# A change to a kernel

A Trainium2 kernel in Tile for eight cores. Each change is traced through the code before it is run; then its result is given, and at the end why.

## The inputs

From the reference program:

~~~python
kernel_name = 'mk_hybrid_d1_jaxref_r8_71bbf6'
~~~

The reference program's inputs, by name, type and shape, before any split over the cores:

~~~text
L0_attn_a_in_features: bfloat16 [8, 512, 128]
L0_attn_a_w_q: bfloat16 [1024, 128]
L0_attn_a_w_k: bfloat16 [1024, 128]
L0_attn_a_w_v: bfloat16 [1024, 128]
L0_attn_a_w_o: bfloat16 [128, 1024]
L0_attn_b_Wq: bfloat16 [16, 128, 64]
L0_attn_b_Wk: bfloat16 [16, 128, 64]
L0_attn_b_Wv: bfloat16 [16, 128, 64]
L0_attn_b_Wo: bfloat16 [1024, 128]
L0_attn_b_gamma: bfloat16 [128]
L0_attn_b_beta: bfloat16 [128]
L0_ffn_Win: bfloat16 [128, 64]
L0_ffn_bin_: bfloat16 [64]
L0_ffn_W1: bfloat16 [64, 16]
L0_ffn_b1: bfloat16 [64, 16]
L0_ffn_W2: bfloat16 [64, 16]
L0_ffn_b2: bfloat16 [64]
L0_ffn_Wout: bfloat16 [64, 128]
L0_ffn_bout: bfloat16 [128]
~~~

## The kernel

This version passes the check below.

~~~python
from concourse import bass, mybir
F32 = mybir.dt.float32
BF16 = mybir.dt.bfloat16
ACT = mybir.ActivationFunctionType
ALU = mybir.AluOpType
def input_shard_spec():
    return {"L0_attn_a_in_features": (("core_a", "core_b", "hbm"), None, None)}
def kernel(tc, ins, outs):
    nc = tc.nc
    x_in = ins["L0_attn_a_in_features"]
    out = outs[0]
    with (
        tc.sbuf_pool(name="const", bufs=1) as cp,
        tc.sbuf_pool(name="work", bufs=1) as wp,
        tc.psum_pool(name="ps", bufs=1) as pp,
    ):
        def mm_tile(shape, dt=F32, name="mm"):
            return pp.tile(shape, dt, tag="mm", bufs=2, name=name)
        x0 = cp.tile([128, 4, 128], BF16, name="x0")
        nc.sync.dma_start(out=x0[:], in_=x_in[0].rearrange("(t p) d -> p t d", p=128))
        wqa = cp.tile([128, 8, 128], BF16, name="wqa")
        wka = cp.tile([128, 8, 128], BF16, name="wka")
        wva = cp.tile([128, 8, 128], BF16, name="wva")
        woa = cp.tile([128, 1024], BF16, name="woa")
        nc.scalar.dma_start(out=wqa[:], in_=ins["L0_attn_a_w_q"][:, :].rearrange("(p c) i -> p c i", p=128))
        nc.sync.dma_start(out=wka[:], in_=ins["L0_attn_a_w_k"][:, :].rearrange("(p c) i -> p c i", p=128))
        nc.scalar.dma_start(out=wva[:], in_=ins["L0_attn_a_w_v"][:, :].rearrange("(p c) i -> p c i", p=128))
        nc.sync.dma_start(out=woa[:], in_=ins["L0_attn_a_w_o"][:, :])
        wqb = cp.tile([128, 16, 64], BF16, name="wqb")
        wkb = cp.tile([128, 16, 64], BF16, name="wkb")
        wvb = cp.tile([128, 16, 64], BF16, name="wvb")
        wob = cp.tile([128, 8, 128], BF16, name="wob")
        win = cp.tile([128, 2, 64], BF16, name="win")
        binf = cp.tile([128, 1], BF16, name="binf")
        w1 = cp.tile([128, 8], BF16, name="w1")
        b1 = cp.tile([128, 8], BF16, name="b1")
        w2 = cp.tile([128, 8], BF16, name="w2")
        w2f = cp.tile([64, 16], BF16, name="w2f")
        b1f = cp.tile([64, 16], BF16, name="b1f")
        b2 = cp.tile([64, 1], BF16, name="b2")
        wout = cp.tile([128, 128], BF16, name="wout")
        woutb = cp.tile([65, 128], BF16, name="woutb")
        gam = cp.tile([128, 128], BF16, name="gam")
        bet = cp.tile([128, 128], BF16, name="bet")
        i = ins
        g = nc.gpsimd
        for k in range(2):
            nc.scalar.dma_start(out=win[:, k, :], in_=i["L0_ffn_Win"][:, :])
            hs = slice(64 * k, 64 * k + 64)
            nc.scalar.dma_start(out=wout[hs, :], in_=i["L0_ffn_Wout"][:, :])
            nc.scalar.dma_start(out=w1[hs, :], in_=i["L0_ffn_W1"][:, 8 * k : 8 * k + 8])
            nc.scalar.dma_start(out=b1[hs, :], in_=i["L0_ffn_b1"][:, 8 * k : 8 * k + 8])
            nc.scalar.dma_start(out=w2[hs, :], in_=i["L0_ffn_W2"][:, 8 * k : 8 * k + 8])
            nc.scalar.dma_start(out=binf[hs, :], in_=i["L0_ffn_bin_"][:].unsqueeze(1))
        nc.sync.dma_start(out=w2f[:], in_=i["L0_ffn_W2"][:, :])
        nc.sync.dma_start(out=b1f[:], in_=i["L0_ffn_b1"][:, :])
        nc.sync.dma_start(out=b2[:], in_=i["L0_ffn_b2"][:].unsqueeze(1))
        nc.sync.dma_start(out=woutb[0:64, :], in_=i["L0_ffn_Wout"][:, :])
        nc.sync.dma_start(out=woutb[64:65, :], in_=i["L0_ffn_bout"][:].unsqueeze(0))
        nc.sync.dma_start(out=wqb[:], in_=i["L0_attn_b_Wq"][:, :, :].rearrange("h d e -> d h e"))
        nc.sync.dma_start(out=wkb[:], in_=i["L0_attn_b_Wk"][:, :, :].rearrange("h d e -> d h e"))
        nc.sync.dma_start(out=wvb[:], in_=i["L0_attn_b_Wv"][:, :, :].rearrange("h d e -> d h e"))
        nc.sync.dma_start(out=wob[:], in_=i["L0_attn_b_Wo"][:, :].rearrange("(c p) d -> p c d", p=128))
        nc.sync.dma_start(out=gam[:], in_=i["L0_attn_b_gamma"][:].partition_broadcast(128))
        nc.sync.dma_start(out=bet[:], in_=i["L0_attn_b_beta"][:].partition_broadcast(128))
        ident = cp.tile([128, 128], BF16, name="ident")
        nc.vector.memset(ident[:], 1.0)
        g.affine_select(ident[:], ident[:], pattern=[[1, 128]], compare_op=ALU.is_equal, fill=0.0, base=0, channel_multiplier=-1)
        mhalf = cp.tile([128, 4], F32, name="mhalf")
        nc.vector.memset(mhalf[:], -0.5)
        def rstd_of(var, eps, n, name):
            ve = wp.tile([128, n], F32, name=f"ve_{name}")
            rs = wp.tile([128, n], F32, name=f"rs_{name}")
            nc.vector.tensor_scalar_add(ve[:], var, eps)
            g.tensor_tensor(rs[:], ve[:], mhalf[:, :n], ALU.pow)
            return rs
        def layernorm_T(x, ts, xnT, name, xn_keep=None):
            n = len(ts)
            st = wp.tile([128, n, 6], F32, name=f"st_{name}")
            mv = wp.tile([128, n, 2], F32, name=f"mv_{name}")
            for j, t in enumerate(ts):
                nc.vector.bn_stats(st[:, j, :], x[:, t, :])
                nc.vector.bn_aggr(mv[:, j, :], st[:, j, :])
            rs = rstd_of(mv[:, :, 1], 1e-5, n, name)
            xn = xn_keep if xn_keep is not None else wp.tile([128, 4, 128], BF16, name=f"xn_{name}")
            for j, t in enumerate(ts):
                nc.vector.tensor_scalar(xn[:, t, :], x[:, t, :], mv[:, j, 0:1], rs[:, j : j + 1], ALU.subtract, ALU.mult)
            pt = mm_tile([128, n, 128], BF16, name=f"pt_{name}")
            for j, t in enumerate(ts):
                nc.tensor.transpose(pt[:, j, :], xn[:, t, :], ident[:])
            nc.any.tensor_copy(xnT[:, ts[0] * 128 : (ts[-1] + 1) * 128].rearrange("p (t q) -> p t q", q=128), pt[:])
            return xn
        amat = cp.tile([128, 128], BF16, name="amat")
        bmat = cp.tile([128, 128], BF16, name="bmat")
        pa = mm_tile([128, 128], name="pa")
        for c in range(8):
            nc.tensor.matmul(pa[:], lhsT=wqa[:, c, :], rhs=wka[:, c, :], start=c == 0, stop=c == 7)
        nc.any.tensor_copy(amat[:], pa[:])
        woT = cp.tile([128, 8, 128], BF16, name="woT")
        pw = mm_tile([128, 8, 128], BF16, name="pw")
        wov = woa[:].rearrange("o (p c) -> o p c", c=8)
        for c in range(8):
            nc.tensor.transpose(pw[:, c, :], wov[:, :, c], ident[:])
        nc.any.tensor_copy(woT[:], pw[:])
        pb = mm_tile([128, 128], name="pb")
        for c in range(8):
            nc.tensor.matmul(pb[:], lhsT=wva[:, c, :], rhs=woT[:, c, :], start=c == 0, stop=c == 7)
        nc.any.tensor_copy(bmat[:], pb[:])
        xnT1 = cp.tile([128, 512], BF16, name="xnT1")
        layernorm_T(x0, [0, 1, 2, 3], xnT1, "l1")
        tq = cp.tile([128, 512], BF16, name="tq")
        ptq = mm_tile([128, 512], name="ptq")
        nc.tensor.matmul(ptq[:], lhsT=amat[:], rhs=xnT1[:], start=True, stop=True)
        nc.any.tensor_copy(tq[:], ptq[:])
        vb = cp.tile([128, 4, 132], BF16, name="vb")
        nc.vector.memset(vb[:, :, 128:129], 1.0)
        pvb = mm_tile([128, 4, 128], name="pvb")
        for t in range(4):
            nc.tensor.matmul(pvb[:, t, :], lhsT=xnT1[:, t * 128 : t * 128 + 128], rhs=bmat[:], start=True, stop=True)
        nc.any.tensor_copy(vb[:, :, 0:128], pvb[:])
        x1 = cp.tile([128, 4, 128], F32, name="x1")
        lsum = cp.tile([128, 68], F32, name="lsum")
        pe_tiles = []
        for kt in range(4):
            w = 512 - kt * 128
            ps = pp.tile([128, 1024], F32, tag="S", bufs=2, name="s_a")
            nc.tensor.matmul(ps[:, :w], lhsT=xnT1[:, kt * 128 : kt * 128 + 128], rhs=tq[:, kt * 128 :], start=True, stop=True)
            pe = wp.tile([128, w], BF16, name=f"pa_{kt}")
            nc.scalar.activation(pe[:], ps[:, :w], ACT.Exp, scale=1.0 / 32.0)
            g.affine_select(pe[:, 0:128], pe[:, 0:128], pattern=[[1, 128]], compare_op=ALU.is_ge, fill=0.0, base=0, channel_multiplier=-1)
            pe_tiles.append(pe)
        for t in range(4):
            po = pp.tile([128, 455], F32, tag="pv", bufs=2, name="po_a")
            for kt in range(t + 1):
                nc.tensor.matmul(po[:, 0:129], lhsT=pe_tiles[kt][:, (t - kt) * 128 : (t - kt) * 128 + 128], rhs=vb[:, kt, 0:129], start=kt == 0, stop=kt == t)
            nc.vector.reciprocal(lsum[:, 64 + t : 65 + t], po[:, 128:129])
            nc.vector.scalar_tensor_tensor(x1[:, t, :], po[:, 0:128], lsum[:, 64 + t : 65 + t], x0[:, t, :], ALU.mult, ALU.add)
        nb1 = cp.tile([128, 8], F32, name="nb1")
        g.tensor_scalar(nb1[:], b1[:], -1.0, None, ALU.mult)
        w1s = cp.tile([128, 8], F32, name="w1s")
        g.tensor_copy(w1s[:], w1[:])
        w2s = cp.tile([128, 8], F32, name="w2s")
        g.tensor_copy(w2s[:], w2[:])
        w2o = cp.tile([128, 8, 128], BF16, name="w2o")
        for c in range(8):
            g.tensor_scalar(w2o[:, c, :], wout[:], w2s[:, c : c + 1], None, ALU.mult)
        tmp16 = cp.tile([64, 16], F32, name="tmp16")
        g.tensor_tensor(tmp16[:], w2f[:], b1f[:], ALU.mult)
        gs = cp.tile([64, 1], F32, name="gs")
        nc.vector.reduce_sum(gs[:], tmp16[:], axis=mybir.AxisListType.X)
        g0 = cp.tile([65, 128], BF16, name="g0")
        nc.vector.memset(g0[:], 1.0)
        nc.vector.tensor_scalar(g0[0:64, :], g0[0:64, :], gs[:], b2[:], ALU.mult, ALU.add) if False else None
        gs2 = cp.tile([64, 1], F32, name="gs2")
        nc.vector.tensor_tensor(gs2[:], gs[:], b2[:], ALU.add)
        nc.vector.tensor_scalar(g0[0:64, :], g0[0:64, :], gs2[:], None, ALU.mult)
        pcb = mm_tile([128, 128], name="pcb")
        nc.tensor.matmul(pcb[:], lhsT=g0[:], rhs=woutb[:], start=True, stop=True)
        cb = cp.tile([128, 128], F32, name="cb")
        nc.any.tensor_copy(cb[:], pcb[:])
        def ffn(x, xnT, ts, dst, name):
            n = len(ts)
            w = n * 128
            cols = slice(ts[0] * 128, ts[0] * 128 + w)
            xc = wp.tile([128, n, 128], F32, name=f"xc_{name}")
            for j, t in enumerate(ts):
                g.tensor_tensor(xc[:, j, :], x[:, t, :], cb[:], ALU.add)
            ps = mm_tile([128, w], name=f"ps_{name}")
            nc.tensor.matmul(ps[:], lhsT=win[:].rearrange("p k m -> p (k m)"), rhs=xnT[:, cols], start=True, stop=True)
            s = wp.tile([128, w], BF16, name=f"s_{name}")
            nc.vector.tensor_scalar(s[:], ps[:], binf[:], None, ALU.add)
            h = wp.tile([128, 8, w], BF16, name=f"h_{name}")
            for c in range(8):
                nc.vector.tensor_scalar(h[:, c, :], s[:], w1s[:, c : c + 1], nb1[:, c : c + 1], ALU.mult, ALU.max)
            po = mm_tile([128, n, 128], name=f"pf_{name}")
            for j in range(n):
                for c in range(8):
                    nc.tensor.matmul(po[:, j, :], lhsT=h[:, c, j * 128 : j * 128 + 128], rhs=w2o[:, c, :], start=c == 0, stop=c == 7)
            nc.vector.tensor_tensor(dst[:, ts[0] : ts[0] + n, :], po[:], xc[:], ALU.add)
        xnT2 = cp.tile([128, 512], BF16, name="xnT2")
        x2 = cp.tile([128, 4, 128], F32, name="x2")
        for hh, ts in enumerate(([0, 1], [2, 3])):
            layernorm_T(x1, ts, xnT2, f"l2_{hh}")
            ffn(x1, xnT2, ts, x2, f"f1_{hh}")
        wqT = cp.tile([128, 8, 128], BF16, name="wqT")
        wkT = cp.tile([128, 8, 128], BF16, name="wkT")
        for src, dst in ((wqb, wqT), (wkb, wkT)):
            pw = mm_tile([128, 8, 128], BF16, name="pwqk")
            for c in range(8):
                nc.tensor.transpose(pw[:, c, :], src[:, 2 * c : 2 * c + 2, :].rearrange("p h e -> p (h e)"), ident[:])
            nc.any.tensor_copy(dst[:], pw[:])
        ah = cp.tile([128, 16, 128], BF16, name="ah")
        for q4 in range(2):
            for par in range(2):
                pah = mm_tile([128, 4, 128], name="pah")
                r = slice(64 * par, 64 * par + 64)
                for c in range(4):
                    nc.tensor.matmul(pah[:, c, :], lhsT=wqT[r, q4 * 4 + c, :], rhs=wkT[r, q4 * 4 + c, :], start=True, stop=True)
                nc.any.tensor_copy(ah[:].rearrange("p (a c b) j -> p a c b j", a=2, b=2)[:, q4, :, par, :], pah[:])
        xn3 = cp.tile([128, 4, 128], BF16, name="xn3")
        xnT3 = cp.tile([128, 512], BF16, name="xnT3")
        va = cp.tile([128, 4, 16, 65], BF16, name="va")
        nc.vector.memset(va[:, :, :, 64:65], 1.0)
        x2b = cp.tile([128, 4, 128], F32, name="x2b")
        x3 = cp.tile([128, 4, 128], F32, name="x3")
        xnT4 = cp.tile([128, 512], BF16, name="xnT4")
        x4 = cp.tile([128, 4, 128], BF16, name="x4")
        PVG = [(0, 6), (6, 11), (11, 16)]
        def attn_b(t):
            layernorm_T(x2, [t], xnT3, f"l3_{t}", xn_keep=xn3)
            g.tensor_tensor(x2b[:, t, :], x2[:, t, :], bet[:], ALU.add)
            qc = slice(t * 128, t * 128 + 128)
            th = wp.tile([128, 16, 128], BF16, name="th", bufs=2)
            for q4 in range(4):
                pth = mm_tile([128, 4, 128], name="pth")
                for c in range(4):
                    nc.tensor.matmul(pth[:, c, :], lhsT=ah[:, q4 * 4 + c, :], rhs=xnT3[:, qc], start=True, stop=True)
                nc.any.tensor_copy(th[:, q4 * 4 : q4 * 4 + 4, :], pth[:])
            for hf in range(2):
                pv = mm_tile([128, 8, 64], name="pvv")
                nc.tensor.matmul(pv[:].rearrange("p h e -> p (h e)"), lhsT=xnT3[:, qc], rhs=wvb[:, hf * 8 : hf * 8 + 8, :].rearrange("p h e -> p (h e)"), start=True, stop=True)
                nc.any.tensor_copy(va[:, t, hf * 8 : hf * 8 + 8, 0:64], pv[:])
            blocks = [(q4, kt) for q4 in range(4) for kt in range(t, -1, -1)]
            pexp = wp.tile([128, 16, 512], BF16, name="pexp", bufs=2)
            loc = {}
            for b0 in range(0, len(blocks), 2):
                ps = pp.tile([128, 1024], F32, tag="S", bufs=2, name="s_b")
                for u in range(2):
                    q4, kt = blocks[b0 + u]
                    loc[(q4, kt)] = b0 + u
                    nc.tensor.matmul(ps[:, u * 512 : u * 512 + 512], lhsT=xnT3[:, kt * 128 : kt * 128 + 128], rhs=th[:, q4 * 4 : q4 * 4 + 4, :].rearrange("p h q -> p (h q)"), start=True, stop=True)
                nc.scalar.activation(pexp[:, b0 : b0 + 2, :].rearrange("p a q -> p (a q)"), ps[:], ACT.Exp, scale=0.125)
                for u in range(2):
                    q4, kt = blocks[b0 + u]
                    if kt == t:
                        dg = pexp[:, b0 + u, :].rearrange("p (h q) -> p h q", q=128)
                        g.affine_select(dg, dg, pattern=[[0, 4], [1, 128]], compare_op=ALU.is_ge, fill=0.0, base=0, channel_multiplier=-1)
            ctx = wp.tile([128, 16, 64], BF16, name="ctx", bufs=2)
            for (h0, h1) in PVG:
                n = h1 - h0
                po = pp.tile([128, 455], F32, tag="pv", bufs=2, name="po_b")
                for h in range(h0, h1):
                    for kt in range(t + 1):
                        nc.tensor.matmul(po[:, (h - h0) * 65 : (h - h0) * 65 + 65], lhsT=pexp[:, loc[(h // 4, kt)], (h % 4) * 128 : (h % 4) * 128 + 128], rhs=va[:, kt, h, :], start=kt == 0, stop=kt == t)
                pv3 = po[:, 0 : n * 65].rearrange("p (h e) -> p h e", e=65)
                rl = lsum[:, t * 16 + h0 : t * 16 + h1]
                nc.vector.reciprocal(rl, pv3[:, :, 64])
                nc.vector.tensor_tensor(ctx[:, h0:h1, :], pv3[:, :, 0:64], rl.unsqueeze(2).to_broadcast([128, n, 64]), ALU.mult)
            ctxT = wp.tile([128, 8, 128], BF16, name="ctxT", bufs=2)
            pct = mm_tile([128, 8, 128], BF16, name="pct")
            for c in range(8):
                nc.tensor.transpose(pct[:, c, :], ctx[:, 2 * c : 2 * c + 2, :].rearrange("p h e -> p (h e)"), ident[:])
            nc.any.tensor_copy(ctxT[:], pct[:])
            py = mm_tile([128, 128], name="py")
            for c in range(8):
                nc.tensor.matmul(py[:], lhsT=ctxT[:, c, :], rhs=wob[:, c, :], start=c == 0, stop=c == 7)
            y = wp.tile([128, 128], F32, name="y", bufs=2)
            nc.vector.tensor_tensor(y[:], py[:], xn3[:, t, :], ALU.add)
            st = wp.tile([128, 6], F32, name="sty", bufs=2)
            mv = wp.tile([128, 2], F32, name="mvy", bufs=2)
            nc.vector.bn_stats(st[:], y[:])
            nc.vector.bn_aggr(mv[:], st[:])
            rs = rstd_of(mv[:, 1:2], 1e-3, 1, f"y{t}")
            yg = wp.tile([128, 128], F32, name="yg", bufs=2)
            nc.vector.scalar_tensor_tensor(yg[:], y[:], mv[:, 0:1], gam[:], ALU.subtract, ALU.mult)
            nc.vector.scalar_tensor_tensor(x3[:, t, :], yg[:], rs[:], x2b[:, t, :], ALU.mult, ALU.add)
            layernorm_T(x3, [t], xnT4, f"l4_{t}")
            ffn(x3, xnT4, [t], x4, f"f2_{t}")
        for t in range(4):
            attn_b(t)
            every = wp.tile([128, 8, 128], BF16, name=f"every{t}")
            mine = x4[:, t, :]
            with tc.collective(replica_groups=[list(range(8))], shared_outs=[every[:]], sems=1) as cc:
                (recv,) = cc.sems
                cc.remote_dma_broadcast_einops(every[:], mine, remote_sem=recv, repeat="R p f -> S p R f")
                cc.wait_inc(recv, 16, acquire=[every[:]])
            nc.sync.dma_start(out=out[:, t * 128 : t * 128 + 128, :].rearrange("b p d -> p b d"), in_=every[:])
~~~

## The check

Each version is built for the chip and then run in the instruction-level simulator with its race detector on. The run must end, and the outputs must be finite and agree with the reference within bounds. A version can fail by a data race, a semaphore race, a deadlock, NaN or inf, wrong values, a read of memory that it has not written, or a refusal by the build. The simulator fills memory that was never written with NaN and refuses most reads of bytes that still belong to an earlier tile. Tile gives a tile its slot at its first write; tiles of one tag take their slots in the order in which the code first writes them, while other ready work may be reordered; a deadlock over slots is found when the kernel is built.

## Change 1, to the kernel above

~~~diff
--- before.py
+++ after.py
@@ -4,7 +4,7 @@
 ACT = mybir.ActivationFunctionType
 ALU = mybir.AluOpType
 def input_shard_spec():
-    return {"L0_attn_a_in_features": (("core_a", "core_b", "hbm"), None, None)}
+    return {}
 def kernel(tc, ins, outs):
     nc = tc.nc
     x_in = ins["L0_attn_a_in_features"]
@@ -16,58 +16,56 @@
     ):
         def mm_tile(shape, dt=F32, name="mm"):
             return pp.tile(shape, dt, tag="mm", bufs=2, name=name)
+        ff = lambda n: ins["L0_ffn_" + n]
+        g = nc.gpsimd
         x0 = cp.tile([128, 4, 128], BF16, name="x0")
-        nc.sync.dma_start(out=x0[:], in_=x_in[0].rearrange("(t p) d -> p t d", p=128))
+        pid = nc.sync.partition_id()
+        nc.sync.dma_start(out=x0[:], in_=x_in[bass.ds(pid, 1), :, :].rearrange("b (t p) d -> p (b t) d", p=128))
         wqa = cp.tile([128, 8, 128], BF16, name="wqa")
         wka = cp.tile([128, 8, 128], BF16, name="wka")
         wva = cp.tile([128, 8, 128], BF16, name="wva")
         woa = cp.tile([128, 1024], BF16, name="woa")
         nc.scalar.dma_start(out=wqa[:], in_=ins["L0_attn_a_w_q"][:, :].rearrange("(p c) i -> p c i", p=128))
         nc.sync.dma_start(out=wka[:], in_=ins["L0_attn_a_w_k"][:, :].rearrange("(p c) i -> p c i", p=128))
-        nc.scalar.dma_start(out=wva[:], in_=ins["L0_attn_a_w_v"][:, :].rearrange("(p c) i -> p c i", p=128))
-        nc.sync.dma_start(out=woa[:], in_=ins["L0_attn_a_w_o"][:, :])
+        nc.scalar.dma_start(out=woa[:], in_=ins["L0_attn_a_w_o"][:, :])
+        nc.sync.dma_start(out=wva[:], in_=ins["L0_attn_a_w_v"][:, :].rearrange("(p c) i -> p c i", p=128))
+        win = cp.tile([128, 2, 64], BF16, name="win")
+        wout = cp.tile([128, 128], BF16, name="wout")
+        w1 = cp.tile([128, 8], BF16, name="w1")
+        b1 = cp.tile([128, 8], BF16, name="b1")
+        w2 = cp.tile([128, 8], BF16, name="w2")
+        binf = cp.tile([128, 1], BF16, name="binf")
+        b2 = cp.tile([128, 1], BF16, name="b2")
+        bout = cp.tile([1, 128], BF16, name="bout")
+        nc.sync.dma_start(out=win[:], in_=ff("Win")[:, :].unsqueeze(1).to_broadcast([128, 2, 64]))
+        for tl, nm in ((w1, "W1"), (b1, "b1"), (w2, "W2")):
+            for k in range(2):
+                g.dma_start(out=tl[64 * k : 64 * k + 64, :], in_=ff(nm)[:, 8 * k : 8 * k + 8])
+        for k in range(2):
+            hs = slice(64 * k, 64 * k + 64)
+            nc.scalar.dma_start(out=wout[hs, :], in_=ff("Wout")[:, :])
+            nc.scalar.dma_start(out=binf[hs, :], in_=ff("bin_")[:].unsqueeze(1))
+            nc.scalar.dma_start(out=b2[hs, :], in_=ff("b2")[:].unsqueeze(1))
+        nc.scalar.dma_start(out=bout[:], in_=ff("bout")[:].unsqueeze(0))
         wqb = cp.tile([128, 16, 64], BF16, name="wqb")
         wkb = cp.tile([128, 16, 64], BF16, name="wkb")
         wvb = cp.tile([128, 16, 64], BF16, name="wvb")
         wob = cp.tile([128, 8, 128], BF16, name="wob")
-        win = cp.tile([128, 2, 64], BF16, name="win")
-        binf = cp.tile([128, 1], BF16, name="binf")
-        w1 = cp.tile([128, 8], BF16, name="w1")
-        b1 = cp.tile([128, 8], BF16, name="b1")
-        w2 = cp.tile([128, 8], BF16, name="w2")
-        w2f = cp.tile([64, 16], BF16, name="w2f")
-        b1f = cp.tile([64, 16], BF16, name="b1f")
-        b2 = cp.tile([64, 1], BF16, name="b2")
-        wout = cp.tile([128, 128], BF16, name="wout")
-        woutb = cp.tile([65, 128], BF16, name="woutb")
         gam = cp.tile([128, 128], BF16, name="gam")
         bet = cp.tile([128, 128], BF16, name="bet")
-        i = ins
-        g = nc.gpsimd
-        for k in range(2):
-            nc.scalar.dma_start(out=win[:, k, :], in_=i["L0_ffn_Win"][:, :])
-            hs = slice(64 * k, 64 * k + 64)
-            nc.scalar.dma_start(out=wout[hs, :], in_=i["L0_ffn_Wout"][:, :])
-            nc.scalar.dma_start(out=w1[hs, :], in_=i["L0_ffn_W1"][:, 8 * k : 8 * k + 8])
-            nc.scalar.dma_start(out=b1[hs, :], in_=i["L0_ffn_b1"][:, 8 * k : 8 * k + 8])
-            nc.scalar.dma_start(out=w2[hs, :], in_=i["L0_ffn_W2"][:, 8 * k : 8 * k + 8])
-            nc.scalar.dma_start(out=binf[hs, :], in_=i["L0_ffn_bin_"][:].unsqueeze(1))
-        nc.sync.dma_start(out=w2f[:], in_=i["L0_ffn_W2"][:, :])
-        nc.sync.dma_start(out=b1f[:], in_=i["L0_ffn_b1"][:, :])
-        nc.sync.dma_start(out=b2[:], in_=i["L0_ffn_b2"][:].unsqueeze(1))
-        nc.sync.dma_start(out=woutb[0:64, :], in_=i["L0_ffn_Wout"][:, :])
-        nc.sync.dma_start(out=woutb[64:65, :], in_=i["L0_ffn_bout"][:].unsqueeze(0))
-        nc.sync.dma_start(out=wqb[:], in_=i["L0_attn_b_Wq"][:, :, :].rearrange("h d e -> d h e"))
-        nc.sync.dma_start(out=wkb[:], in_=i["L0_attn_b_Wk"][:, :, :].rearrange("h d e -> d h e"))
-        nc.sync.dma_start(out=wvb[:], in_=i["L0_attn_b_Wv"][:, :, :].rearrange("h d e -> d h e"))
-        nc.sync.dma_start(out=wob[:], in_=i["L0_attn_b_Wo"][:, :].rearrange("(c p) d -> p c d", p=128))
-        nc.sync.dma_start(out=gam[:], in_=i["L0_attn_b_gamma"][:].partition_broadcast(128))
-        nc.sync.dma_start(out=bet[:], in_=i["L0_attn_b_beta"][:].partition_broadcast(128))
+        nc.sync.dma_start(out=wqb[:], in_=ins["L0_attn_b_Wq"][:, :, :].rearrange("h d e -> d h e"))
+        nc.sync.dma_start(out=wkb[:], in_=ins["L0_attn_b_Wk"][:, :, :].rearrange("h d e -> d h e"))
+        nc.sync.dma_start(out=wvb[:], in_=ins["L0_attn_b_Wv"][:, :, :].rearrange("h d e -> d h e"))
+        nc.sync.dma_start(out=wob[:], in_=ins["L0_attn_b_Wo"][:, :].rearrange("(c p) d -> p c d", p=128))
+        nc.sync.dma_start(out=gam[:], in_=ins["L0_attn_b_gamma"][:].partition_broadcast(128))
+        nc.sync.dma_start(out=bet[:], in_=ins["L0_attn_b_beta"][:].partition_broadcast(128))
         ident = cp.tile([128, 128], BF16, name="ident")
         nc.vector.memset(ident[:], 1.0)
         g.affine_select(ident[:], ident[:], pattern=[[1, 128]], compare_op=ALU.is_equal, fill=0.0, base=0, channel_multiplier=-1)
         mhalf = cp.tile([128, 4], F32, name="mhalf")
         nc.vector.memset(mhalf[:], -0.5)
+        warm = cp.tile([128, 4], F32, name="warm")
+        nc.scalar.activation(warm[:], mhalf[:], ACT.Exp)
         def rstd_of(var, eps, n, name):
             ve = wp.tile([128, n], F32, name=f"ve_{name}")
             rs = wp.tile([128, n], F32, name=f"rs_{name}")
@@ -88,76 +86,48 @@
             pt = mm_tile([128, n, 128], BF16, name=f"pt_{name}")
             for j, t in enumerate(ts):
                 nc.tensor.transpose(pt[:, j, :], xn[:, t, :], ident[:])
-            nc.any.tensor_copy(xnT[:, ts[0] * 128 : (ts[-1] + 1) * 128].rearrange("p (t q) -> p t q", q=128), pt[:])
+            nc.vector.tensor_copy(xnT[:, ts[0] * 128 : (ts[-1] + 1) * 128].rearrange("p (t q) -> p t q", q=128), pt[:])
             return xn
         amat = cp.tile([128, 128], BF16, name="amat")
         bmat = cp.tile([128, 128], BF16, name="bmat")
         pa = mm_tile([128, 128], name="pa")
         for c in range(8):
             nc.tensor.matmul(pa[:], lhsT=wqa[:, c, :], rhs=wka[:, c, :], start=c == 0, stop=c == 7)
-        nc.any.tensor_copy(amat[:], pa[:])
+        nc.scalar.copy(amat[:], pa[:])
         woT = cp.tile([128, 8, 128], BF16, name="woT")
         pw = mm_tile([128, 8, 128], BF16, name="pw")
         wov = woa[:].rearrange("o (p c) -> o p c", c=8)
         for c in range(8):
             nc.tensor.transpose(pw[:, c, :], wov[:, :, c], ident[:])
-        nc.any.tensor_copy(woT[:], pw[:])
+        nc.scalar.copy(woT[:], pw[:])
         pb = mm_tile([128, 128], name="pb")
         for c in range(8):
             nc.tensor.matmul(pb[:], lhsT=wva[:, c, :], rhs=woT[:, c, :], start=c == 0, stop=c == 7)
-        nc.any.tensor_copy(bmat[:], pb[:])
-        xnT1 = cp.tile([128, 512], BF16, name="xnT1")
-        layernorm_T(x0, [0, 1, 2, 3], xnT1, "l1")
-        tq = cp.tile([128, 512], BF16, name="tq")
-        ptq = mm_tile([128, 512], name="ptq")
-        nc.tensor.matmul(ptq[:], lhsT=amat[:], rhs=xnT1[:], start=True, stop=True)
-        nc.any.tensor_copy(tq[:], ptq[:])
-        vb = cp.tile([128, 4, 132], BF16, name="vb")
-        nc.vector.memset(vb[:, :, 128:129], 1.0)
-        pvb = mm_tile([128, 4, 128], name="pvb")
-        for t in range(4):
-            nc.tensor.matmul(pvb[:, t, :], lhsT=xnT1[:, t * 128 : t * 128 + 128], rhs=bmat[:], start=True, stop=True)
-        nc.any.tensor_copy(vb[:, :, 0:128], pvb[:])
-        x1 = cp.tile([128, 4, 128], F32, name="x1")
-        lsum = cp.tile([128, 68], F32, name="lsum")
-        pe_tiles = []
-        for kt in range(4):
-            w = 512 - kt * 128
-            ps = pp.tile([128, 1024], F32, tag="S", bufs=2, name="s_a")
-            nc.tensor.matmul(ps[:, :w], lhsT=xnT1[:, kt * 128 : kt * 128 + 128], rhs=tq[:, kt * 128 :], start=True, stop=True)
-            pe = wp.tile([128, w], BF16, name=f"pa_{kt}")
-            nc.scalar.activation(pe[:], ps[:, :w], ACT.Exp, scale=1.0 / 32.0)
-            g.affine_select(pe[:, 0:128], pe[:, 0:128], pattern=[[1, 128]], compare_op=ALU.is_ge, fill=0.0, base=0, channel_multiplier=-1)
-            pe_tiles.append(pe)
-        for t in range(4):
-            po = pp.tile([128, 455], F32, tag="pv", bufs=2, name="po_a")
-            for kt in range(t + 1):
-                nc.tensor.matmul(po[:, 0:129], lhsT=pe_tiles[kt][:, (t - kt) * 128 : (t - kt) * 128 + 128], rhs=vb[:, kt, 0:129], start=kt == 0, stop=kt == t)
-            nc.vector.reciprocal(lsum[:, 64 + t : 65 + t], po[:, 128:129])
-            nc.vector.scalar_tensor_tensor(x1[:, t, :], po[:, 0:128], lsum[:, 64 + t : 65 + t], x0[:, t, :], ALU.mult, ALU.add)
+        nc.scalar.copy(bmat[:], pb[:])
         nb1 = cp.tile([128, 8], F32, name="nb1")
         g.tensor_scalar(nb1[:], b1[:], -1.0, None, ALU.mult)
         w1s = cp.tile([128, 8], F32, name="w1s")
         g.tensor_copy(w1s[:], w1[:])
         w2s = cp.tile([128, 8], F32, name="w2s")
         g.tensor_copy(w2s[:], w2[:])
+        tmp8 = cp.tile([128, 8], F32, name="tmp8")
+        g.tensor_tensor(tmp8[:], w2s[:], b1[:], ALU.mult)
         w2o = cp.tile([128, 8, 128], BF16, name="w2o")
-        for c in range(8):
-            g.tensor_scalar(w2o[:, c, :], wout[:], w2s[:, c : c + 1], None, ALU.mult)
-        tmp16 = cp.tile([64, 16], F32, name="tmp16")
-        g.tensor_tensor(tmp16[:], w2f[:], b1f[:], ALU.mult)
-        gs = cp.tile([64, 1], F32, name="gs")
-        nc.vector.reduce_sum(gs[:], tmp16[:], axis=mybir.AxisListType.X)
-        g0 = cp.tile([65, 128], BF16, name="g0")
-        nc.vector.memset(g0[:], 1.0)
-        nc.vector.tensor_scalar(g0[0:64, :], g0[0:64, :], gs[:], b2[:], ALU.mult, ALU.add) if False else None
-        gs2 = cp.tile([64, 1], F32, name="gs2")
-        nc.vector.tensor_tensor(gs2[:], gs[:], b2[:], ALU.add)
-        nc.vector.tensor_scalar(g0[0:64, :], g0[0:64, :], gs2[:], None, ALU.mult)
-        pcb = mm_tile([128, 128], name="pcb")
-        nc.tensor.matmul(pcb[:], lhsT=g0[:], rhs=woutb[:], start=True, stop=True)
+        g.tensor_tensor(w2o[:], wout[:].unsqueeze(1).to_broadcast([128, 8, 128]), w2s[:].unsqueeze(2).to_broadcast([128, 8, 128]), ALU.mult)
         cb = cp.tile([128, 128], F32, name="cb")
-        nc.any.tensor_copy(cb[:], pcb[:])
+        def ffn_const():
+            gs = cp.tile([128, 1], F32, name="gs")
+            nc.vector.reduce_sum(gs[:], tmp8[:], axis=mybir.AxisListType.X)
+            gs2 = cp.tile([128, 1], F32, name="gs2")
+            nc.vector.scalar_tensor_tensor(gs2[:], b2[:], 0.5, gs[:], ALU.mult, ALU.add)
+            g0 = cp.tile([128, 128], BF16, name="g0")
+            nc.vector.tensor_copy(g0[:], gs2[:].to_broadcast([128, 128]))
+            one1 = cp.tile([1, 128], BF16, name="one1")
+            nc.vector.memset(one1[:], 1.0)
+            pcb = mm_tile([128, 128], name="pcb")
+            nc.tensor.matmul(pcb[:], lhsT=g0[:], rhs=wout[:], start=True, stop=False)
+            nc.tensor.matmul(pcb[:], lhsT=one1[:], rhs=bout[:], start=False, stop=True)
+            nc.scalar.copy(cb[:], pcb[:])
         def ffn(x, xnT, ts, dst, name):
             n = len(ts)
             w = n * 128
@@ -177,26 +147,14 @@
                 for c in range(8):
                     nc.tensor.matmul(po[:, j, :], lhsT=h[:, c, j * 128 : j * 128 + 128], rhs=w2o[:, c, :], start=c == 0, stop=c == 7)
             nc.vector.tensor_tensor(dst[:, ts[0] : ts[0] + n, :], po[:], xc[:], ALU.add)
+        xnT1 = cp.tile([128, 512], BF16, name="xnT1")
+        tq = cp.tile([128, 512], BF16, name="tq")
+        vb = cp.tile([128, 4, 132], BF16, name="vb")
+        nc.vector.memset(vb[:, :, 128:129], 1.0)
+        x1 = cp.tile([128, 4, 128], F32, name="x1")
+        lsum = cp.tile([128, 68], F32, name="lsum")
         xnT2 = cp.tile([128, 512], BF16, name="xnT2")
         x2 = cp.tile([128, 4, 128], F32, name="x2")
-        for hh, ts in enumerate(([0, 1], [2, 3])):
-            layernorm_T(x1, ts, xnT2, f"l2_{hh}")
-            ffn(x1, xnT2, ts, x2, f"f1_{hh}")
-        wqT = cp.tile([128, 8, 128], BF16, name="wqT")
-        wkT = cp.tile([128, 8, 128], BF16, name="wkT")
-        for src, dst in ((wqb, wqT), (wkb, wkT)):
-            pw = mm_tile([128, 8, 128], BF16, name="pwqk")
-            for c in range(8):
-                nc.tensor.transpose(pw[:, c, :], src[:, 2 * c : 2 * c + 2, :].rearrange("p h e -> p (h e)"), ident[:])
-            nc.any.tensor_copy(dst[:], pw[:])
-        ah = cp.tile([128, 16, 128], BF16, name="ah")
-        for q4 in range(2):
-            for par in range(2):
-                pah = mm_tile([128, 4, 128], name="pah")
-                r = slice(64 * par, 64 * par + 64)
-                for c in range(4):
-                    nc.tensor.matmul(pah[:, c, :], lhsT=wqT[r, q4 * 4 + c, :], rhs=wkT[r, q4 * 4 + c, :], start=True, stop=True)
-                nc.any.tensor_copy(ah[:].rearrange("p (a c b) j -> p a c b j", a=2, b=2)[:, q4, :, par, :], pah[:])
         xn3 = cp.tile([128, 4, 128], BF16, name="xn3")
         xnT3 = cp.tile([128, 512], BF16, name="xnT3")
         va = cp.tile([128, 4, 16, 65], BF16, name="va")
@@ -205,12 +163,59 @@
         x3 = cp.tile([128, 4, 128], F32, name="x3")
         xnT4 = cp.tile([128, 512], BF16, name="xnT4")
         x4 = cp.tile([128, 4, 128], BF16, name="x4")
+        ah = cp.tile([128, 16, 128], BF16, name="ah")
+        def f1(ts):
+            layernorm_T(x0, ts, xnT1, f"l1_{ts[0]}")
+            w = len(ts) * 128
+            cs = slice(ts[0] * 128, ts[0] * 128 + w)
+            ptq = mm_tile([128, w], name="ptq")
+            nc.tensor.matmul(ptq[:], lhsT=amat[:], rhs=xnT1[:, cs], start=True, stop=True)
+            nc.vector.tensor_copy(tq[:, cs], ptq[:])
+        def f1v(ts):
+            pvb = mm_tile([128, len(ts), 128], name="pvb")
+            for j, t in enumerate(ts):
+                nc.tensor.matmul(pvb[:, j, :], lhsT=xnT1[:, t * 128 : t * 128 + 128], rhs=bmat[:], start=True, stop=True)
+            nc.scalar.copy(vb[:, ts[0] : ts[0] + len(ts), 0:128], pvb[:])
+        def f2(t):
+            w = (t + 1) * 128
+            qc = slice(t * 128, t * 128 + 128)
+            ps = pp.tile([128, 1024], F32, tag="S", bufs=2, name="s_a")
+            for kt in range(t, -1, -1):
+                nc.tensor.matmul(ps[:, kt * 128 : kt * 128 + 128], lhsT=xnT1[:, kt * 128 : kt * 128 + 128], rhs=tq[:, qc], start=True, stop=True)
+            pe = wp.tile([128, 4, 128], BF16, name=f"pa_{t}")
+            nc.scalar.activation(pe[:, 0 : t + 1, :].rearrange("p a q -> p (a q)"), ps[:, :w], ACT.Exp, scale=1.0 / 32.0)
+            g.affine_select(pe[:, t, :], pe[:, t, :], pattern=[[1, 128]], compare_op=ALU.is_ge, fill=0.0, base=0, channel_multiplier=-1)
+            po = pp.tile([128, 455], F32, tag="pv", bufs=2, name="po_a")
+            for kt in range(t + 1):
+                nc.tensor.matmul(po[:, 0:129], lhsT=pe[:, kt, :], rhs=vb[:, kt, 0:129], start=kt == 0, stop=kt == t)
+            nc.vector.reciprocal(lsum[:, 64 + t : 65 + t], po[:, 128:129])
+            nc.vector.scalar_tensor_tensor(x1[:, t, :], po[:, 0:128], lsum[:, 64 + t : 65 + t], x0[:, t, :], ALU.mult, ALU.add)
+        def f3(ts):
+            layernorm_T(x1, ts, xnT2, f"l2_{ts[0]}")
+            ffn(x1, xnT2, ts, x2, f"f1_{ts[0]}")
+        def fold_b():
+            wqT = cp.tile([128, 8, 128], BF16, name="wqT")
+            wkT = cp.tile([128, 8, 128], BF16, name="wkT")
+            for src, dst in ((wqb, wqT), (wkb, wkT)):
+                pw = mm_tile([128, 8, 128], BF16, name="pwqk")
+                for c in range(8):
+                    nc.tensor.transpose(pw[:, c, :], src[:, 2 * c : 2 * c + 2, :].rearrange("p h e -> p (h e)"), ident[:])
+                nc.scalar.copy(dst[:], pw[:])
+            for q4 in range(2):
+                for par in range(2):
+                    pah = mm_tile([128, 4, 128], name="pah")
+                    r = slice(64 * par, 64 * par + 64)
+                    for c in range(4):
+                        nc.tensor.matmul(pah[:, c, :], lhsT=wqT[r, q4 * 4 + c, :], rhs=wkT[r, q4 * 4 + c, :], start=True, stop=True)
+                    nc.scalar.copy(ah[:].rearrange("p (a c b) j -> p a c b j", a=2, b=2)[:, q4, :, par, :], pah[:])
         PVG = [(0, 6), (6, 11), (11, 16)]
-        def attn_b(t):
+        ths = {}
+        def f4(t):
             layernorm_T(x2, [t], xnT3, f"l3_{t}", xn_keep=xn3)
             g.tensor_tensor(x2b[:, t, :], x2[:, t, :], bet[:], ALU.add)
             qc = slice(t * 128, t * 128 + 128)
             th = wp.tile([128, 16, 128], BF16, name="th", bufs=2)
+            ths[t] = th
             for q4 in range(4):
                 pth = mm_tile([128, 4, 128], name="pth")
                 for c in range(4):
@@ -219,7 +224,10 @@
             for hf in range(2):
                 pv = mm_tile([128, 8, 64], name="pvv")
                 nc.tensor.matmul(pv[:].rearrange("p h e -> p (h e)"), lhsT=xnT3[:, qc], rhs=wvb[:, hf * 8 : hf * 8 + 8, :].rearrange("p h e -> p (h e)"), start=True, stop=True)
-                nc.any.tensor_copy(va[:, t, hf * 8 : hf * 8 + 8, 0:64], pv[:])
+                nc.vector.tensor_copy(va[:, t, hf * 8 : hf * 8 + 8, 0:64], pv[:])
+        pys = {}
+        def b_(t):
+            th = ths[t]
             blocks = [(q4, kt) for q4 in range(4) for kt in range(t, -1, -1)]
             pexp = wp.tile([128, 16, 512], BF16, name="pexp", bufs=2)
             loc = {}
@@ -250,12 +258,15 @@
             pct = mm_tile([128, 8, 128], BF16, name="pct")
             for c in range(8):
                 nc.tensor.transpose(pct[:, c, :], ctx[:, 2 * c : 2 * c + 2, :].rearrange("p h e -> p (h e)"), ident[:])
-            nc.any.tensor_copy(ctxT[:], pct[:])
+            nc.vector.tensor_copy(ctxT[:], pct[:])
             py = mm_tile([128, 128], name="py")
             for c in range(8):
                 nc.tensor.matmul(py[:], lhsT=ctxT[:, c, :], rhs=wob[:, c, :], start=c == 0, stop=c == 7)
             y = wp.tile([128, 128], F32, name="y", bufs=2)
             nc.vector.tensor_tensor(y[:], py[:], xn3[:, t, :], ALU.add)
+            pys[t] = y
+        def g_(t):
+            y = pys[t]
             st = wp.tile([128, 6], F32, name="sty", bufs=2)
             mv = wp.tile([128, 2], F32, name="mvy", bufs=2)
             nc.vector.bn_stats(st[:], y[:])
@@ -266,12 +277,39 @@
             nc.vector.scalar_tensor_tensor(x3[:, t, :], yg[:], rs[:], x2b[:, t, :], ALU.mult, ALU.add)
             layernorm_T(x3, [t], xnT4, f"l4_{t}")
             ffn(x3, xnT4, [t], x4, f"f2_{t}")
-        for t in range(4):
-            attn_b(t)
-            every = wp.tile([128, 8, 128], BF16, name=f"every{t}")
-            mine = x4[:, t, :]
+        def gather(t0, n):
+            every = wp.tile([128, 8, n * 128], BF16, name=f"every{t0}")
+            mine = x4[:, t0 : t0 + n, :].rearrange("p t f -> p (t f)")
             with tc.collective(replica_groups=[list(range(8))], shared_outs=[every[:]], sems=1) as cc:
                 (recv,) = cc.sems
                 cc.remote_dma_broadcast_einops(every[:], mine, remote_sem=recv, repeat="R p f -> S p R f")
                 cc.wait_inc(recv, 16, acquire=[every[:]])
-            nc.sync.dma_start(out=out[:, t * 128 : t * 128 + 128, :].rearrange("b p d -> p b d"), in_=every[:])
+            for j in range(n):
+                t = t0 + j
+                nc.sync.dma_start(out=out[:, t * 128 : t * 128 + 128, :].rearrange("b p d -> p b d"), in_=every[:, :, j * 128 : j * 128 + 128])
+        f1([0, 1])
+        f1v([0, 1])
+        f2(0)
+        f2(1)
+        ffn_const()
+        f3([0, 1])
+        f1([2, 3])
+        f1v([2, 3])
+        f2(2)
+        f2(3)
+        fold_b()
+        f4(0)
+        f4(1)
+        f3([2, 3])
+        b_(0)
+        f4(2)
+        b_(1)
+        g_(0)
+        f4(3)
+        b_(2)
+        g_(1)
+        b_(3)
+        g_(2)
+        gather(0, 3)
+        g_(3)
+        gather(3, 1)
~~~

### Trace

**Step 1. The diff, hunk by hunk.**
- `input_shard_spec` returns `{}`, and `x0` is loaded from `x_in[bass.ds(pid, 1), :, :]` with `pid = nc.sync.partition_id()`.
- Weight loads change queue. `win` loads by a broadcast source; `b2` becomes [128,1], with new `bout` [1,128]; `w2f`, `b1f`, `woutb` go.
- `warm` is a new [128,4] Exp output.
- Several `nc.any.tensor_copy` become `nc.vector` or `nc.scalar` copies.
- The FFN constant is rebuilt from `tmp8`, `gs`, `gs2`, `g0`, `one1`, two matmuls into `pcb` (tag mm).
- `w2o` becomes one broadcast multiply.
- Attention a becomes `f1`, `f1v`, `f2` (tags mm, S, pv); attention b becomes `f4`, `b_`, `g_`, called interleaved.
- Four gathers become two, `every0` [128,8,384] and `every3` [128,8,128].

**Step 2. The input slice.** The output is indexed `out[:, t * 128 ...]` as `b p d` with eight b, so the unsharded input should hold eight batches. With no shard entry each core is meant to see all of them and take row `pid`. The rearrange `b (t p) d -> p (b t) d` gives 1·4 groups, the shape [128,4,128] of `x0`. The offset is produced on sync and used by a sync DMA, so it stays on one engine. Does core r's `pid` equal its place in the gather? The group is `list(range(8))`, and the natural reading is that partition id r is entry r. The earlier axis order (core_a, core_b, hbm) is not used any more. The lines that define the id are not printed; nothing visible contradicts the mapping.

**Step 3. Loads.** `win` takes a source [128,1,64] broadcast to [128,2,64]; a DMA source may repeat under the Trainium skill's DMA page, only a repeated destination is harmful. `w1`, `b1`, `w2` each get k=0 into 0:64 and k=1 into 64:128, covering all rows. `wout`, `binf`, `b2` likewise. `bout` is one full row. No removed name (`i`, `w2f`, `b1f`, `woutb`) occurs in the remaining lines.

**Step 4. FFN constant.** Is the halved bias right? On partition p of half k, `tmp8` holds W2·b1 over eight columns, `gs` their sum, `gs2 = 0.5*b2 + gs`. `wout` repeats in both halves, so contraction over 128 partitions gives the sum of both eight-column sums plus b2, times Wout. The second matmul adds ones times `bout` with K=1. This equals the old constant. `start=True, stop=False` then `start=False, stop=True` on the same 128 columns, adjacent in issue: bits set by the first, added to by the second. `cb` is written in `ffn_const()`, called before `f3([0, 1])`, the first `ffn`. That closes the read of `cb`.

**Step 5. `w2o` and small operands.** `wout` [128,1,128] and `w2s` [128,8,1] both broadcast to [128,8,128]; element (c,j) is wout[j]·w2s[c], as before. All operands are in SBUF, so GpSimd may take them. Mixed bf16 and fp32 inputs also occur in the kept `g.tensor_tensor(x2b..., x2, bet)`. `warm` reads `mhalf` after its memset. The scalar and vector copies read PSUM, which both engines may do.

**Step 6. Attention a.** `f1([0, 1])` fills `xnT1` columns 0:256 and `tq` 0:256; `f1v` fills `vb` 0 and 1, with the ones column set earlier. `f2(0)`: w=128, one matmul at kt=0, Exp over 0:128, mask on `pe[:, 0, :]`, then `po` from `vb[:, 0]`. `f2(1)`: kt=1 writes 128:256, kt=0 writes 0:128, Exp reads 0:256, all written. `f2(3)`: 512 fp32 columns fill exactly one bank. Each score matmul is a single start group, so the clearing of bits in the bank leaves the finished data alone, as the Trainium skill's PSUM page states that bits, not data, are cleared. Partitions are keys, columns queries; condition q − k ≥ 0 keeps the causal part. Slices kt > t of `pe` are never read. `f2(2)` and `f2(3)` follow `f1([2, 3])` and `f1v([2, 3])`.

**Step 7. PSUM slots.** mm is two slots of at most 2 KiB, S two of 4 KiB, pv two of one bank: 2+4+2 = 8 banks, unchanged. Can the mm order cycle? In `ffn`, `ps` is released by the write of `s`, and `po` needs only `h`, derived from `s`. In `fold_b` each `pw` or `pah` is drained by a scalar copy before the second-next. No mm tile waits for a later mm tile, so none closes a cycle.

**Step 8. Interleaved reuse in attention b.** `th` has two slots: f4(0) slot 0, f4(1) slot 1, b_(0) reads slot 0, f4(2) takes slot 0; b_(1) reads slot 1, f4(3) takes slot 1; b_(2), b_(3) follow. Every reader precedes the reuse. `y`: b_(0), b_(1), then g_(0) reads y0, b_(2) reuses it; g_(1) reads y1, b_(3) reuses that. y2 is read by g_(2), y3 by g_(3). Closed by the call list. `f4(0)` needs `ah` (fold_b, before) and `x2` 0 (f3([0,1]), before); `f4(2)` comes after `f3([2, 3])`. `b_(1)` reads `va` 0 and 1 and `xnT3` 0:256, both made. The ones column of `va` is set by the kept memset. For t=0 there are four blocks, paired; for t=3 sixteen, the size of `pexp`.

**Step 9. Names and space.** `l1_0`, `l1_2`, `l2_0`, `l2_2`, `f1_0`, `f1_2` are distinct. Growth is about one extra 1 KiB `xn` and 1.5 KiB of `pe`; `every` is 6 + 2 KiB against four of 2 KiB.

**Step 10. Gathers.** `gather(0, 3)` comes after `g_(2)`, so `x4` 0..2 are written. `mine` is [128,384] contiguous, `every` [128,8,384], matching `p R f`. The wait of 16 is unchanged; does it depend on length? The count line lies inside the collective helper, not printed; the pattern, peers and repeat are the same and only f grows. Each gather has its own `sems=1` and its own tile, so no increment is shared in the printed lines. `g_(3)` writes `x4[:, 3, :]`, disjoint from the bytes in flight. All cores run the same list, so the collectives meet in the same order. The output copies take columns j·128 of `every` for t = 0, 1, 2, and the second gather j=0, t=3; all 512 rows are stored, after the acquire.

**Step 11. Weighing.** No fault was found. The riskiest new access is the register-indexed read of `x_in`; `replica_groups=[list(range(8))]` closes it only if partition ids follow that order. The wider gather under the same count of 16 is second. The forecast is a pass.

Verdict before the run: it passes the check (chance of passing: 80 in 100).

### Result

The version passed the check.

## Why change 1 passed

A near version read memory that it had not written, or went out of bounds:

~~~text
concourse.bass_interp.WorkerFailure: Worker process crashed during simulation: 1 (exit code 1), 2 (exit code 1), 3 (exit code 1), 4 (exit code 1), 5 (exit code 1), 6 (exit code 1), 7 (exit code 1), 8 (exit code 1)
Worker 1 raised RuntimeError: Attempt to read data for sbuf tensor cb_199 (id: 36) accessed memory that's uninitialized
(The other workers' errors are in this exception's `raised`, and on stderr.)
~~~

From that version to this one:

~~~diff
--- before.py
+++ after.py
@@ -292,4 +292,5 @@
         f2(0)
         f2(1)
+        ffn_const()
         f3([0, 1])
         f1([2, 3])
@@ -297,5 +298,4 @@
         f2(2)
         f2(3)
-        ffn_const()
         fold_b()
         f4(0)
~~~

The place where the near version broke is the new order of helper calls around `cb`. `cb = cp.tile([128, 128], F32, name="cb")` now stands outside `ffn_const()`, so the tile exists before anything fills it. Its only writer is `nc.scalar.copy(cb[:], pcb[:])` inside that function. Its readers are the adds `g.tensor_tensor(xc[:, j, :], x[:, t, :], cb[:], ALU.add)` in `ffn`, first reached through `f3([0, 1])`.

In this version `ffn_const()` is called between `f2(1)` and `f3([0, 1])`. The copy is therefore traced before the add, and the add depends on it.

The near version called `ffn_const()` only after `f2(3)`, so `f3([0, 1])` read `cb` with no earlier writer to depend on. Its message says so: `sbuf tensor cb_199` "accessed memory that's uninitialized". The two versions differ only in the place of that call.

The rule comes from the code and the message: a tile read needs its write earlier in the traced program, and a later write gives it nothing to wait for.

The gathers keep their count because the broadcast with `repeat=` into the SBUF tile `every` is here a push in which each of eight senders adds 2, so 16 does not depend on length.

On a chip. No chip run of this version is shown, and a pass in the simulator leaves that open.

The trace in hindsight. The forecast was right. Step 4 decided it: "called before `f3([0, 1])`, the first `ffn`" names the order that the near version broke. Step 11 ranks the indexed read of `x_in` and the wider gather as riskier, although the call order was the place where the near version failed.

Step 9's "about one extra 1 KiB `xn` and 1.5 KiB of `pe`" is right: two `xn_l1` and four `pe` of 1024 bytes replace one and 2560 bytes.

Steps 2 and 10 rested on lines not printed. The pass settles both for the simulator: partition ids match the group order, and 16 suits the wider push, as eight senders times 2 gives.

To carry over. When setup code moves into a helper called from a reordered list, find for each tile created outside it the first call that reads the tile, and check that the helper writing it is called earlier.
